# A change to a kernel

A Trainium2 kernel in raw Bass. Each change is traced through the code before it is run; then its result is given, and at the end why.

## The inputs

From the reference program:

~~~python
kernel_name = 'mk_decoder_preln_d1_seqx_r4_fae1e5'
~~~

The reference program's inputs, by name, type and shape:

~~~text
x: float32 [2, 1024, 256]
ctx_768: float32 [2, 154, 192]
L0_attn_Wq: float32 [256, 256]
L0_attn_bq: float32 [256]
L0_attn_Wk: float32 [256, 256]
L0_attn_bk: float32 [256]
L0_attn_Wv: float32 [256, 256]
L0_attn_bv: float32 [256]
L0_attn_Wo: float32 [256, 256]
L0_attn_bo: float32 [256]
L0_xattn_w_q: float32 [256, 1024]
L0_xattn_w_k: float32 [192, 1024]
L0_xattn_w_v: float32 [192, 1024]
L0_xattn_w_o: float32 [1024, 256]
L0_xattn_b_o: float32 [256]
L0_ffn_w_router: float32 [16, 256]
L0_ffn_gate_up_proj: float32 [16, 256, 1024]
L0_ffn_down_proj: float32 [16, 512, 256]
L0_ffn_w_gate: float32 [512, 256]
L0_ffn_w_up: float32 [512, 256]
L0_ffn_w_down: float32 [256, 512]
~~~

## The kernel

This version passes the check below. Parts that the changes do not touch are left out, as marked.

~~~python
from contextlib import ExitStack
import numpy as np
import concourse.bass as bass
from concourse import mybir
F32 = mybir.dt.float32
BF16 = mybir.dt.bfloat16
U32 = mybir.dt.uint32
I32 = mybir.dt.int32
ALU = mybir.AluOpType
ACT = mybir.ActivationFunctionType
AX = mybir.AxisListType
P = 128
B, S, C = 2, 1024, 256
CB = 4
CT = CB * P
NCH = B * S // CT
FC = C // P
NBLK = B * S // P
EPS = 1e-5
NEG = -1.0e30
H, HD = 16, 16
GH = 4
NG = B * H // GH
VW = 32
SELF_SCALE = HD ** -0.5
Q_PART = (0, 0, 0, 1, 1, 2)
K_PART = (0, 1, 2, 0, 1, 0)
NPROD = len(Q_PART)
RUNS = ((0, 3), (3, 2), (5, 1))
KROWS = NPROD * HD
KROWS_M = KROWS + 3
QB = S // P
STEPS = [(qc, kb) for qc in range(S // CT) for kb in [*range(qc * CB, (qc + 1) * CB), *range(qc * CB)]]
NST = len(STEPS)
UNITS = [(h, qb) for h in range(GH) for qb in (0,1,2,3,4,5,6,7)]
NU = len(UNITS)
UNITS_AT = {2: 4, 3: 4, 4: 4, 5: 4, 6: 4, 7: 4, 8: 4, 9: 4}
UNIT_STEPS = list(UNITS_AT)
assert sum(UNITS_AT.values()) == NU
SPLIT_STEP = UNIT_STEPS[-1] + 1
TURN_STEP = (CB + 1, 1)
TURNS = NU + 3
P_SLOTS, S_SLOTS = 8, 3
XH, XD = 16, 64
SK, CD = 154, 192
CK = CD // 2
PAIRS = XH // 2
PK = 2 * SK
KC = 103
NKC = 3
XI = XH * XD
XSCALE = XD ** -0.5
XU = PAIRS * CB
T_LAG, PV_LAG = 3, 5
E, F = 16, 512
FF = F // P
WS = 4
NT = 32
def bcast_rows(v):
    return v.rearrange("(o n) -> o n", o=1).to_broadcast((P, v.shape[0]))
def build(nc, x, ctxT, wq, bq, wk, bk, wv, bv, wo, bo, wqx, wkx, wvx, wox, box, wr, wgu, wdn, wsg, wsu, wsd, out):
    parts_d = nc.dram_tensor("qk_parts", (3, 2, B, C, S), BF16, kind="Internal").ap()
    vx_d = nc.dram_tensor("cross_values", (B, SK, XI), F32, kind="Internal").ap()
    xg_d = nc.dram_tensor("expert_rows_in", (NT * P, C), F32, kind="Internal").ap()
    yg_d = nc.dram_tensor("expert_rows_out", (NT * P, C), F32, kind="Internal").ap()
    with ExitStack() as ctx:
        def sb(name, shape, dt=F32, where=ctx):
            return where.enter_context(nc.sbuf_tensor(name, shape, dt))
        def sem(name):
            return ctx.enter_context(nc.semaphore(name))
        x_all = sb("x_all", [P, NBLK, C])
        ident = sb("ident", [P, P])
# ... lines 73 to 75 left out
        before = sb("before", [P, P], BF16)
        onesb = sb("onesb", [P, P], BF16)
        xn_all = sb("xn_all", [P, NBLK, C])
# ... lines 79 to 87 left out
        wr_s = sb("wr_s", [P, FC, E])
# ... lines 89 to 128 left out
                xnT_all = sb("xnT_all", [P, FC, B * S], F32, late)
                wsg_s = sb("wsg_s", [P, FC, F], F32, late)
                wsu_s = sb("wsu_s", [P, FC, F], F32, late)
                wsd_s = sb("wsd_s", [P, FF, C], F32, late)
        with ExitStack() as moe:
            sgl = sb("sgl", [P, CT], F32, moe)
            shT = sb("shT", [P, FF, CT], F32, moe)
            lg_all = sb("lg_all", [P, NBLK, E], F32, moe)
            mx = sb("mx", [P, NBLK], F32, moe)
            emx = sb("emx", [P, NBLK], F32, moe)
            score = sb("score", [P, NBLK], F32, moe)
# ... lines 140 to 148 left out
            ends = sb("ends", [P, E], F32, moe)
            base_t = sb("base", [P, E], F32, moe)
            posf = sb("posf", [P, NBLK], F32, moe)
            pos = sb("pos", [P, NBLK], U32, moe)
            tno = sb("tno", [1, NT], F32, moe)
            passed = sb("passed", [1, NT, E], F32, moe)
            eotf = sb("eotf", [1, NT], F32, moe)
            eot = sb("eot", [1, NT], I32, moe)
            used = sb("used", [1, NT], F32, moe)
            usedn = sb("usedn", [1, 2], F32, moe)
            filled = sb("filled", [1, 2], I32, moe)
            act_s = [sb(f"act{s}", [P, FF, P], F32, moe) for s in range(2)]
# ... lines 161 to 165 left out
            wdn_s = [sb(f"wdn{s}", [P, FF, C], F32, moe) for s in range(WS)]
        ps = ctx.enter_context(nc.psum_tensor("ps", [P, 8, 512], F32))
        passed_wait = {e: sem(f"passed_{e}") for e in ("dve", "pool", "pe")}
        def wait_apart(eng, name, which, value):
            eng.wait_ge(which, value)
            eng.sem_inc(passed_wait[name], 1)
        class Use:
            def __init__(self, n, slot):
                self.n, self.slot = n, slot
        def use_before(j):
            return Use(j, j % 2)
        def units_of(k):
            first = sum(n for kk, n in UNITS_AT.items() if kk < k)
            return range(first, first + UNITS_AT[k])
        def use_of(g, s, what, u=0, last=False):
            before_out = units_of(TURN_STEP[0])[-1] + 1
            j = {"unit": u + (u >= before_out), "out0": before_out, "max": NU + 1, "out1": NU + 2}[what]
            if last:
                j = {"out0": 0, "out1": 1}[what]
            return Use(g * TURNS + (NU + 1 + j), (NU + 1 + s * TURNS + j) % 2)
        MT_ALL = NU + 1 + (NG - 1) * TURNS + 2 + 2
        class Chain:
            def __init__(self, eng, name):
                self.eng, self.sem, self.base, self.n = eng, sem(name), 0, 0
            def add(self, ins):
                ins.then_inc(self.sem, 1)
                self.n += 1
            def wait(self):
                self.eng.wait_ge(self.sem, self.base + self.n)
            def wait_apart(self, name):
                wait_apart(self.eng, name, self.sem, self.base + self.n)
            def turn(self, i, per):
                self.start, self.per = self.base + self.n, per
                self.base, self.n = i * per + self.start, 0
            def turned(self, turns):
                assert self.n == self.per, (self.n, self.per)
                self.base, self.n = self.start + turns * self.per, 0
# ... lines 203 to 205 left out
        in_cross, in_shared = sem("in_cross"), sem("in_shared")
# ... lines 207 to 221 left out
        ty_ready, yT_ready, wo_done, xn2_ready, box_added = sem("ty_ready"), sem("yT_ready"), sem("wo_done"), sem("xn2_ready"), sem("box_added")
        t2_ready, xnT2_ready = sem("t2_ready"), sem("xnT2_ready")
        vx_free, vx_in = sem("vx_free"), sem("vx_in")
        t3_ready, xnT3_ready = sem("t3_ready"), sem("xnT3_ready")
        var2_ready, rstd2_ready = sem("var2_ready"), sem("rstd2_ready")
        qx_ready, qx_taken = sem("qx_ready"), sem("qx_taken")
        sx_ready, mx_ready, ex_ready, px_ready = sem("sx_ready"), sem("mx_ready"), sem("ex_ready"), sem("px_ready")
# ... lines 229 to 231 left out
        mxl_ready, exp_ready, oh_ready, rank_ready, tno_ready = sem("mxl_ready"), sem("exp_ready"), sem("oh_ready"), sem("rank_ready"), sem("tno_ready")
        xs_ready, pos_ready, eot_ready, scattered = sem("xs_ready"), sem("pos_ready"), sem("eot_ready"), sem("scattered")
        gs_ready, us_ready, gs_silu, hs_ready, us_taken, ds_ready, ds_taken = (sem(n) for n in ("gs_ready", "us_ready", "gs_silu", "hs_ready", "us_taken", "ds_ready", "ds_taken"))
        w_in = [sem(f"w_in{s}") for s in range(WS)]
        xg_in = [sem(f"xg_in{s}") for s in range(WS)]
        te_ready, xgT_ready, ge_ready, ue_ready, silu_ready, he_ready, de_ready, yo_ready = (sem(n) for n in ("te_ready", "xgT_ready", "ge_ready", "ue_ready", "silu_ready", "he_ready", "de_ready", "yo_ready"))
        yo_out = [sem(f"yo_out{s}") for s in range(2)]
# ... lines 239 to 243 left out
        def _(sp):
            def rows(w):
                return w.rearrange("(t p) n -> p t n", p=P)
# ... lines 247 to 265 left out
            def store_parts(b, cc):
                c = b * 2 + cc
                for j, (ready, done) in enumerate(((hi_ready, hi_out), (mid_ready, mid_out), (lo_ready, lo_out))):
                    for qk in range(2):
                        dst = parts_d[j, qk, bass.ds(b, 1), :, bass.ds(cc * CT, CT)].rearrange("o (m p) t -> p (o m) t", p=P)
                        if qk == 0:
                            sp.wait_ge(ready, c + 1)
                        sp.dma_start(dst, qp[:, j, 2 * qk:2 * qk + 2, :]).then_inc(done, 16)
            def load_stacks(g, s):
                for part, st, qk in ((Q_PART, qst, 0), (K_PART, kst, 1)):
                    for j, n in RUNS:
                        if qk == 0:
                            src = parts_d[part[j]:part[j] + 1, qk].to_broadcast((n, B, C, S))
                        else:
                            src = parts_d[part[j]:part[j] + n, qk]
                        src = src.rearrange("a b (g d h) t -> a (b g) d (h t)", h=GH, d=HD)[:, bass.ds(g, 1)]
                        sp.dma_start(st[s][HD * j:HD * (j + n), :, :].rearrange("p h t -> p (h t)"),
                                     src.rearrange("a o d n -> a (o d) n")).then_inc(q_in[s], 16)
            def load_shift(g, s):
                sp.wait_ge(shift_ready, g + 1)
                for j in range(3):
                    sp.dma_start(qst[s][KROWS + j:KROWS + j + 1, :, :].rearrange("o h (b q) -> o (h b) q", q=P),
                                 nmp[:, j, :]).then_inc(shift_in[s], 16)
# ... lines 289 to 294 left out
            sp.sem_inc(lo_out, 32)
            store_parts(0, 0)
            store_parts(0, 1)
            for done in (hi_out, mid_out, lo_out):
                sp.wait_ge(done, 32 * (NCH // 2 + 1))
            load_stacks(0, 0)
            load_stacks(1, 1)
            store_parts(1, 0)
            store_parts(1, 1)
            for done in (hi_out, mid_out, lo_out):
                sp.wait_ge(done, 32 * (NCH + 1))
            load_shift(0, 0)
            load_shift(1, 1)
# ... lines 308 to 331 left out
            def load_tile(t, s):
                e = sp.value_load(eot[0:1, bass.ds(t, 1)], min_val=0, max_val=E - 1)
                row = sp.snap(t)
                sp.dma_start(xg[s][:], xg_d.rearrange("(t p) c -> t p c", p=P)[bass.ds(row, 1)].rearrange("o p c -> (o p) c")).then_inc(xg_in[s], 16)
                sp.dma_start(wgu_s[s][:], wgu[bass.ds(e, 1)].rearrange("o (t p) n -> p (o t) n", p=P)).then_inc(w_in[s], 16)
                sp.dma_start(wdn_s[s][:], wdn[bass.ds(e, 1)].rearrange("o (t p) n -> p (o t) n", p=P)).then_inc(w_in[s], 16)
            for s in range(WS):
                load_tile(s, s)
            with sp.Fori(1, NT // WS) as i:
                for s in range(WS):
                    sp.wait_ge(de_ready, i * WS + (s + 1 - WS))
                    load_tile(i * WS + s, s)
            for n in range(4):
                sp.wait_ge(out_ready, n + 1)
                sp.dma_start(out.rearrange("b (k p) c -> p (b k) c", p=P)[:, 4 * n:4 * n + 4, :], x_all[:, 4 * n:4 * n + 4, :]).then_inc(stored, 16)
            sp.wait_ge(stored, 64)
            for s in range(2):
                sp.wait_ge(yo_out[s], 16 * (NT // 2 + 1))
        @block.gpsimd
        def _(pool):
            chain = Chain(pool, "pool_chain")
            def do(ins):
                chain.add(ins)
                chain.wait()
            def tri(t, op, fill, base=0):
                return pool.affine_select(out=t[:], in_=t[:], compare_op=op, fill=fill, base=base,
                                          pattern=[[-1, P]], channel_multiplier=1)
            def powers(ready, done, turn):
                wait_apart(pool, "pool", ready, turn + 1)
                do(pool.tensor_scalar(vpe[:], mv[:, :, 1], EPS, None, ALU.add))
                pool.tensor_tensor(rstd[:], vpe[:], mhalf[:], ALU.pow).then_inc(done, 1)
# ... lines 363 to 397 left out
            def copy_values(g, s):
                src = v_all[:].rearrange("p b g k n -> p (b g) k n")[:, bass.ds(g, 1)].rearrange("p o k (h d) -> p (o k) h d", h=GH)
                pool.tensor_copy(vp[s][:, :, :, 0:HD], src).then_inc(vp_ready[s], 1)
# ... lines 401 to 410 left out
            for c in range(NCH):
                powers(var2_ready, rstd2_ready, c)
                pool.wait_ge(xn2_ready, c + 1)
                for k in range(c * CB, c * CB + CB):
                    chain.add(pool.tensor_tensor(x_all[:, k, :], x_all[:, k, :], box_s[:], ALU.add))
                chain.wait()
                pool.sem_inc(box_added, 1)
            with pool.Fori(0, NCH) as c:
                chain.turn(c, 1)
                powers(var2_ready, rstd2_ready, c + NCH)
            chain.turned(NCH)
            pool.wait_ge(ox_act, NCH * PAIRS // 2)
            pool.wait_ge(ox_dve, NCH * PAIRS // 2)
            do(pool.iota(em99[:], [[1, E]], base=-99, channel_multiplier=0, allow_small_or_imprecise_dtypes=True))
            do(pool.iota(steps128[:], [[P, NBLK]], base=0, channel_multiplier=0, allow_small_or_imprecise_dtypes=True))
            do(pool.iota(tno[:], [[1, NT]], base=0, channel_multiplier=0, allow_small_or_imprecise_dtypes=True))
            do(pool.memset(ones_e[:], 1.0))
            pool.sem_inc(tno_ready, 1)
            pool.wait_ge(zero_rows, 16 * (2 * NT - E))
            pool.wait_ge(pos_ready, 1)
            for k in range(NBLK):
                pool.wait_ge(xs_ready, k + 1)
                pool.indirect_dma_start(out=xg_d, out_offset=bass.IndirectOffsetOnAxis(ap=pos[:, k:k + 1], axis=0),
                                        in_=xn_all[:, k, :], in_offset=None).then_inc(scattered, 16)
            pool.wait_ge(filled_ready, 1)
            pool.wait_ge(scattered, 16 * NBLK)
            counts = [pool.value_load(filled[0:1, s:s + 1], min_val=16 * (E // 2 + 1), max_val=16 * (NT // 2 + 1)) for s in range(2)]
            for s in range(2):
                wait_apart(pool, "pool", yo_out[s], counts[s])
            for k in range(NBLK):
                pool.indirect_dma_start(out=xn_all[:, k, :], out_offset=None, in_=yg_d,
                                        in_offset=bass.IndirectOffsetOnAxis(ap=pos[:, k:k + 1], axis=0)).then_inc(gathered[k // 4], 16)
            pool.wait_ge(ds_taken, NCH + 1)
            for n in range(4):
# ... lines 445 to 451 left out
        def _(act):
# ... lines 453 to 486 left out
            def copy_output(g, qc):
                act.wait_ge(pv_done, g * NST + ((CB, NST)[qc] + 2))
                act.copy(osb[:, qc, :], ps[:, 7, :]).then_inc(o_copied, 1)
            def steps_from_2(g):
                for k in range(2, NST):
                    exps(g, k)
                    if k == CB:
                        copy_output(g, 0)
# ... lines 495 to 513 left out
            with act.Fori(0, NCH) as c:
# ... lines 515 to 517 left out
                for u in range(XU + PV_LAG + 2):
# ... lines 519 to 534 left out
                    if w % CB == CB - 1 and w > 0 and w // CB % 2 == 0 and w // CB < PAIRS:
                        act.wait_ge(ox_ready, c * PAIRS + (w // CB + 1))
                        act.copy(qT[:, w // CB, :], ps[:, 2, :]).then_inc(ox_act, 1)
            def copy_turned(c):
                act.wait_ge(t3_ready, c + 1)
                act.copy(xnT_all[:, :, c * CT:(c + 1) * CT], ps[:, 4 + c % 2 * 2:6 + c % 2 * 2, :]).then_inc(xnT3_ready, 1)
            def silu_shared(c):
                for m in range(FF):
                    act.wait_ge(gs_ready, c * FF + (m + 1))
                    act.wait_ge(hs_ready, c * FF + (m + 1))
                    act.activation(sgl[:], ps[:, 2, :], ACT.Silu).then_inc(gs_silu, 1)
            for c in range(NCH - 1):
                copy_turned(c)
            silu_shared(0)
            copy_turned(NCH - 1)
            silu_shared(1)
            act.wait_ge(mxl_ready, 1)
            act.activation(emx[:], mx[:], ACT.Exp, scale=-1.0).then_inc(exp_ready, 1)
            with act.Fori(2, NCH) as c:
                silu_shared(c)
            for s in range(2):
                act.sem_inc(yo_out[s], 16)
            act.wait_ge(zero_rows, 16 * (2 * NT - E))
            def put_rows(t, s, i1):
                act.wait_ge(de_ready, t + 1)
                act.wait_ge(yo_out[s], i1 * 16)
                act.copy(yo[s][:], ps[:, 6 + s, 0:C]).then_inc(yo_ready, 1)
                dst = yg_d.rearrange("(t p) c -> t p c", p=P)[bass.ds(t, 1)].rearrange("o p c -> (o p) c")
                act.wait_ge(yo_ready, t + 1)
                act.dma_start(dst, yo[s][:]).then_inc(yo_out[s], 16)
            def silu(t, s):
                act.wait_ge(ge_ready, t + 1)
                act.activation(act_s[s][:], ps[:, 2 + 2 * s, :].rearrange("p (f q) -> p f q", f=FF), ACT.Silu).then_inc(silu_ready, 1)
            silu(0, 0)
            with act.Fori(0, NT // 2 - 1) as i:
                silu(i * 2 + 1, 1)
                put_rows(i * 2, 0, i + 1)
                silu(i * 2 + 2, 0)
                put_rows(i * 2 + 1, 1, i + 1)
            silu(NT - 1, 1)
            put_rows(NT - 2, 0, NT // 2)
            put_rows(NT - 1, 1, NT // 2)
        @block.tensor
        def _(pe):
            def mm(out_, lhsT, rhs, start, stop):
                return pe.matmul(out_, lhsT, rhs, start=start, stop=stop, skip_group_check=True)
            pe.wait_ge(in_ctx, 48)
# ... lines 582 to 596 left out
            def turn_rows(src, bank, done):
                for k in range(CB):
                    for f in range(FC):
                        ins = pe.transpose(ps[:, bank + f, k * P:(k + 1) * P], src(k, f), ident[:])
                ins.then_inc(done, 1)
# ... lines 602 to 632 left out
            def turn_max(use):
                pe.wait_ge(m_taken, use.n + 2)
                pe.transpose(ps[:, 2 * use.slot, 0:P], nmax[:], ident[:]).then_inc(m_ready, 1)
            def turn_output(use, g, qc):
                pe.wait_ge(o_copied, g * 2 + (qc + 2))
                pe.wait_ge(m_taken, use.n + 1)
                for k in range(CB):
                    ins = pe.transpose(ps[:, 2 * use.slot, k * P:(k + 1) * P], osb[:, qc, k * P:(k + 1) * P], ident[:])
                ins.then_inc(m_ready, 1)
# ... lines 642 to 673 left out
            def first_steps(g, s, i1):
                pe.wait_ge(vp_ready[s], i1)
                pe.wait_ge(shift_in[s], i1 * 48)
                scores(g, s, 0)
# ... lines 678 to 683 left out
                        def some(h):
                            for u in units[len(units) * h // GH:len(units) * (h + 1) // GH]:
                                max_unit(use_of(g, s, "unit", u), 1 - s, u)
# ... lines 687 to 714 left out
            def project(c):
                pe.wait_ge(yT_ready, c + 1)
                for k in range(CB):
                    for f in range(FC):
                        ins = mm(ps[:, 2 + c % 2 * 2 + k // 2, k % 2 * C:(k % 2 + 1) * C], yT[c % 2][:, f, k * P:(k + 1) * P], wo_s[:, f, :], f == 0, f == FC - 1)
                ins.then_inc(wo_done, 1)
            def turn_normed(c):
                pe.wait_ge(xn2_ready, c + 1)
                if c >= 1:
                    pe.wait_ge(xnT2_ready, c)
                turn_rows(lambda k, f: xn_all[:, c * CB + k, f * P:(f + 1) * P], 6, t2_ready)
# ... lines 726 to 782 left out
            def turn_for_moe(c):
                pe.wait_ge(xn3_ready, c + 1)
                if c >= 2:
                    pe.wait_ge(xnT3_ready, c - 1)
                turn_rows(lambda k, f: xn_all[:, c * CB + k, f * P:(f + 1) * P], 4 + c % 2 * 2, t3_ready)
            def shared_expert(c):
                for m in range(FF):
                    pe.wait_ge(gs_silu, c * FF + (m + 1))
                    for f in range(FC):
                        ins = mm(ps[:, 2, :], wsg_s[:, f, m * P:(m + 1) * P], xnT_all[:, f, bass.ds(c * CT, CT)], f == 0, f == FC - 1)
                    ins.then_inc(gs_ready, 1)
                    pe.wait_ge(us_taken, c * FF + (m + 1))
                    for f in range(FC):
                        ins = mm(ps[:, 3, :], wsu_s[:, f, m * P:(m + 1) * P], xnT_all[:, f, bass.ds(c * CT, CT)], f == 0, f == FC - 1)
                    ins.then_inc(us_ready, 1)
                pe.wait_ge(us_taken, c * FF + (FF + 1))
                pe.wait_ge(ds_taken, c + 1)
                for k in range(CB):
                    for m in range(FF):
                        ins = mm(ps[:, 4 + k // 2, k % 2 * C:(k % 2 + 1) * C], shT[:, m, k * P:(k + 1) * P], wsd_s[:, m, :], m == 0, m == FF - 1)
                ins.then_inc(ds_ready, 1)
            for c in range(NCH - 1):
                turn_for_moe(c)
            pe.wait_ge(in_shared, 48)
            pe.wait_ge(xnT3_ready, NCH - 1)
            shared_expert(0)
            turn_for_moe(NCH - 1)
            pe.wait_ge(x2_ready, NCH + 1)
            pe.wait_ge(xnT3_ready, NCH)
            for k in range(NBLK):
                for f in range(FC):
                    ins = mm(ps[:, 0, k * E:(k + 1) * E], xnT_all[:, f, k * P:(k + 1) * P], wr_s[:, f, :], f == 0, f == FC - 1)
            ins.then_inc(lg_ready, 1)
            shared_expert(1)
            pe.wait_ge(oh_ready, 1)
# ... lines 818 to 826 left out
            def turn_tile(t, s, i1):
                pe.wait_ge(xg_in[s], i1 * 16)
                for f in range(FC):
                    ins = pe.transpose(ps[:, s % 2, f * P:(f + 1) * P], xg[s][:, f * P:(f + 1) * P], ident[:])
                ins.then_inc(te_ready, 1)
            def gate_up(t, s, i1):
                pe.wait_ge(w_in[s], i1 * 32)
                pe.wait_ge(xgT_ready, t + 1)
                for half, done in ((0, ge_ready), (1, ue_ready)):
                    for m in range(FF):
                        for f in range(FC):
                            ins = mm(ps[:, 2 + 2 * (s % 2) + half, m * P:(m + 1) * P], wgu_s[s][:, f, half * F + m * P:half * F + (m + 1) * P],
                                     xgT[s % 2][:, f, :], f == 0, f == FC - 1)
                    ins.then_inc(done, 1)
            def down(t, s):
                pe.wait_ge(he_ready, t + 1)
                for m in range(FF):
                    ins = mm(ps[:, 6 + s % 2, 0:C], hT[s % 2][:, m, :], wdn_s[s][:, m, :], m == 0, m == FF - 1)
                ins.then_inc(de_ready, 1)
# ... lines 846 to 848 left out
            turn_tile(1, 1, 1)
            def tile(t, s, i):
                gate_up(t + 1, (s + 1) % WS, i + 1 + (s + 1) // WS)
                down(t, s)
                turn_tile(t + 2, (s + 2) % WS, i + 1 + (s + 2) // WS)
            with pe.Fori(0, NT // WS - 1) as i:
                for s in range(WS):
                    tile(i * WS + s, s, i)
            i = NT // WS - 1
            for s in range(WS - 2):
                tile(i * WS + s, s, i)
            gate_up(NT - 1, WS - 1, NT // WS)
            down(NT - 2, WS - 2)
            down(NT - 1, WS - 1)
        @block.vector
        def _(dve):
            chain = Chain(dve, "dve_chain")
            def do(ins):
                chain.add(ins)
                chain.wait()
            def norm(block_of, out_of, var, rst, done, turn):
                for k in range(CB):
                    ins = dve.bn_stats(stats[:, k, :], block_of(k))
                    chain.add(ins)
                chain.wait_apart("dve")
                for k in range(CB):
                    ins = dve.bn_aggr(mv[:, k, :], stats[:, k, :])
                ins.then_inc(var, 1)
                dve.wait_ge(rst, turn + 1)
                for k in range(CB):
                    for o in out_of(k):
                        ins = dve.tensor_scalar(o, block_of(k), mv[:, k, 0:1], rstd[:, k:k + 1], ALU.subtract, ALU.mult)
                ins.then_inc(done, 1)
# ... lines 882 to 937 left out
            def take_output(use, i, s, qc):
                dve.wait_ge(m_ready, use.n + 1)
                o = ps[:, 2 * use.slot, :].rearrange("p (k h w) -> p k h w", k=CB, h=GH)
                do(dve.reciprocal(rsum[:, qc], o[:, :, :, HD:HD + 1]))
                dst = y_tok[:, bass.ds(i, 1), qc * CB:(qc + 1) * CB, s * GH * HD:(s + 1) * GH * HD].rearrange("p o k (h d) -> p (o k) h d", h=GH)
                dve.tensor_tensor(dst, o[:, :, :, 0:HD], rsum[:, qc].to_broadcast((P, CB, GH, HD)), ALU.mult).then_inc(m_taken, 1)
# ... lines 944 to 976 left out
                def rows(k):
                    return x_all[:, bass.ds(c * CB + k, 1), :].rearrange("p o c -> p (o c)")
# ... lines 979 to 1008 left out
                norm(rows, lambda k: [xn_all[:, bass.ds(c * CB + k, 1), :].rearrange("p o c -> p (o c)")],
                     var2_ready, rstd2_ready, xn3_ready, c + NCH)
            chain.turned(NCH)
            dve.sem_inc(hs_ready, 1)
            dve.sem_inc(us_taken, 1)
            dve.sem_inc(ds_taken, 1)
            dve.sem_inc(gs_silu, 1)
            def gate_shared(c):
                for m in range(FF):
                    dve.wait_ge(gs_silu, c * FF + (m + 2))
                    dve.wait_ge(us_ready, c * FF + (m + 1))
                    dve.tensor_tensor(shT[:, m, :], sgl[:], ps[:, 3, :], ALU.mult).then_inc(us_taken, 1)
                    dve.wait_ge(us_taken, c * FF + (m + 2))
                    dve.sem_inc(hs_ready, 1)
                dve.wait_ge(ds_ready, c + 1)
                xc = x_all[:, bass.ds(c * CB, CB), :]
                do(dve.tensor_tensor(xc, xc, ps[:, 4:6, :].rearrange("p a (k c) -> p (a k) c", k=2), ALU.add))
                dve.sem_inc(ds_taken, 1)
            gate_shared(0)
            dve.wait_ge(tno_ready, 1)
            dve.wait_ge(lg_ready, 1)
            do(dve.tensor_copy(lg_all[:], ps[:, 0, 0:NBLK * E].rearrange("p (k e) -> p k e", e=E)))
            shape = (P, NBLK, E)
            def per_block(t):
                return t[:].rearrange("p (k o) -> p k o", o=1).to_broadcast(shape)
            def per_expert(t):
                return t[:].rearrange("p (o e) -> p o e", o=1).to_broadcast(shape)
# ... lines 1036 to 1040 left out
            do(dve.tensor_tensor(onehot[:], per_expert(em99), per_block(pick), ALU.is_equal))
            dve.tensor_copy(onehotb[:], onehot[:]).then_inc(oh_ready, 1)
            gate_shared(1)
            dve.wait_ge(rank_ready, 1)
            do(dve.tensor_tensor(over[:], ps[:, 1, 0:E].rearrange("p (e o) -> p e o", o=1).to_broadcast((P, E, NBLK)),
                                 steps128[:].rearrange("p (o k) -> p o k", o=1).to_broadcast((P, E, NBLK)), ALU.is_gt))
            do(dve.tensor_reduce(tiles[:], over[:], AX.X, ALU.add))
            do(dve.tensor_tensor_scan(ends[:], ones_e[:], tiles[:], 0.0, ALU.mult, ALU.add))
            do(dve.tensor_tensor(passed[:], ends[0:1, :].rearrange("p (o e) -> p o e", o=1).to_broadcast((1, NT, E)),
                                 tno[:].rearrange("p (t o) -> p t o", o=1).to_broadcast((1, NT, E)), ALU.is_le))
            do(dve.tensor_reduce(eotf[:], passed[:], AX.X, ALU.add))
            do(dve.tensor_scalar(eotf[:], eotf[:], float(E - 1), None, ALU.min))
            dve.tensor_copy(eot[:], eotf[:]).then_inc(eot_ready, 1)
            do(dve.tensor_tensor(base_t[:], ends[:], tiles[:], ALU.subtract))
            do(dve.tensor_scalar(base_t[:], base_t[:], float(P), None, ALU.mult))
            do(dve.tensor_tensor(cand[:], ps[:, 0, 0:NBLK * E].rearrange("p (k e) -> p k e", e=E), per_expert(base_t), ALU.add))
            do(dve.tensor_tensor(cand[:], cand[:], onehot[:], ALU.mult))
            do(dve.tensor_reduce(posf[:], cand[:], AX.X, ALU.add))
            dve.tensor_copy(pos[:], posf[:]).then_inc(pos_ready, 1)
            do(dve.tensor_tensor(used[:], ends[0:1, E - 1:E].to_broadcast((1, NT)), tno[:], ALU.is_gt))
            do(dve.tensor_reduce(usedn[:], used[:].rearrange("o (i s) -> o s i", s=2), AX.X, ALU.add))
            do(dve.tensor_scalar(usedn[:], usedn[:], 16.0, 16.0, ALU.mult, ALU.add))
            dve.tensor_copy(filled[:], usedn[:]).then_inc(filled_ready, 1)
            dve.wait_ge(exp_ready, 1)
            do(dve.tensor_scalar(score[:], emx[:], 1.0, None, ALU.add))
            do(dve.reciprocal(score[:], score[:]))
            for k in range(NBLK):
                dve.tensor_scalar(xn_all[:, k, :], xn_all[:, k, :], score[:, k:k + 1], None, ALU.mult).then_inc(xs_ready, 1)
            with dve.Fori(0, NCH - 2) as i:
                chain.turn(i, 1)
                gate_shared(i + 2)
            chain.turned(NCH - 2)
            def take_rows(t, s):
                dve.wait_ge(te_ready, t + 1)
                dve.tensor_copy(xgT[s][:], ps[:, s, 0:C].rearrange("p (f q) -> p f q", f=FC)).then_inc(xgT_ready, 1)
            def gated(t, s):
                dve.wait_ge(silu_ready, t + 1)
                dve.wait_ge(ue_ready, t + 1)
                dve.tensor_tensor(hT[s][:], act_s[s][:], ps[:, 3 + 2 * s, :].rearrange("p (f q) -> p f q", f=FF), ALU.mult).then_inc(he_ready, 1)
# ... lines 1080 to 1084 left out
                take_rows(i * 2 + 2, 0)
                gated(i * 2 + 2, 0)
                take_rows(i * 2 + 3, 1)
            gated(NT - 1, 1)
_OUT = ("out_dram", (B, S, C))
def kernel(**inputs):
    import concourse.bacc as bacc
    from concourse.bass_utils import run_bass_kernel_spmd
    def a(name):
        return np.asarray(inputs[name])
    def by_group(w):
        return w.reshape(-1, H // GH, GH, HD).swapaxes(-1, -2).reshape(w.shape)
    arrays = {
        "x": a("x"), "ctxT": a("ctx_768").transpose(2, 0, 1).reshape(CD, B * SK),
        "wq": by_group(a("L0_attn_Wq")), "bq": by_group(a("L0_attn_bq")),
        "wk": by_group(a("L0_attn_Wk")), "bk": by_group(a("L0_attn_bk")),
        "wv": a("L0_attn_Wv"), "bv": a("L0_attn_bv"), "wo": a("L0_attn_Wo"), "bo": a("L0_attn_bo"),
        "wqx": a("L0_xattn_w_q"), "wkx": a("L0_xattn_w_k"), "wvx": a("L0_xattn_w_v"), "wox": a("L0_xattn_w_o"), "box": a("L0_xattn_b_o"),
        "wr": a("L0_ffn_w_router").T, "wgu": a("L0_ffn_gate_up_proj"), "wdn": a("L0_ffn_down_proj"),
        "wsg": a("L0_ffn_w_gate").T, "wsu": a("L0_ffn_w_up").T, "wsd": a("L0_ffn_w_down").T,
    }
    arrays = {k: np.ascontiguousarray(v) for k, v in arrays.items()}
    nc = bacc.Bacc("TRN2", target_bir_lowering=False, num_devices=1)
    aps = {k: nc.dram_tensor(k + "_dram", v.shape, mybir.dt.from_np(v.dtype), kind="ExternalInput").ap() for k, v in arrays.items()}
    out = nc.dram_tensor(_OUT[0], _OUT[1], F32, kind="ExternalOutput").ap()
    build(nc, **aps, out=out)
    r = run_bass_kernel_spmd(nc, [{k + "_dram": v for k, v in arrays.items()}], core_ids=[0])
    return np.asarray(r.results[0][_OUT[0]])
~~~

## The check

Each version is built for the chip and then run in the instruction-level simulator with its race detector on. The run must end, and the outputs must be finite and agree with the reference within bounds. A version can fail by a data race, a semaphore race, a deadlock, NaN or inf, wrong values, a read of memory that it has not written, or a refusal by the build. The simulator fills memory that was never written with NaN and refuses most reads of bytes that still belong to an earlier tile.

## Change 1, to the kernel above

~~~diff
--- before.py
+++ after.py
@@ -4,6 +4,7 @@
 from concourse import mybir
 F32 = mybir.dt.float32
 BF16 = mybir.dt.bfloat16
+F32R = mybir.dt.float32r
 U32 = mybir.dt.uint32
 I32 = mybir.dt.int32
 ALU = mybir.AluOpType
@@ -55,7 +56,9 @@
 E, F = 16, 512
 FF = F // P
 WS = 4
-NT = 32
+NT = B * S // P + E - 1
+NTT = NT + NT % 2
+assert NT % 2 == 1 and NT % WS == WS - 1
 def bcast_rows(v):
     return v.rearrange("(o n) -> o n", o=1).to_broadcast((P, v.shape[0]))
 def build(nc, x, ctxT, wq, bq, wk, bk, wv, bv, wo, bo, wqx, wkx, wvx, wox, box, wr, wgu, wdn, wsg, wsu, wsd, out):
@@ -130,9 +133,18 @@
                 wsg_s = sb("wsg_s", [P, FC, F], F32, late)
                 wsu_s = sb("wsu_s", [P, FC, F], F32, late)
                 wsd_s = sb("wsd_s", [P, FF, C], F32, late)
+                wsg_h, wsg_l = sb("wsg_h", [P, FC, F], F32R, late), sb("wsg_l", [P, FC, F], F32R, late)
+                wsu_h, wsu_l = sb("wsu_h", [P, FC, F], F32R, late), sb("wsu_l", [P, FC, F], F32R, late)
+                wsd_h, wsd_l = sb("wsd_h", [P, FF, C], F32R, late), sb("wsd_l", [P, FF, C], F32R, late)
+                wr_hl = sb("wr_hl", [P, FC, 2 * E], F32R, late)
         with ExitStack() as moe:
-            sgl = sb("sgl", [P, CT], F32, moe)
-            shT = sb("shT", [P, FF, CT], F32, moe)
+            sgl = sb("sgl", [P, 2, CT], F32, moe)
+            prod = sb("prod", [P, 2, CT], F32, moe)
+            shT_h = sb("shT_h", [P, FF, CT], F32R, moe)
+            shT_l = sb("shT_l", [P, FF, CT], F32R, moe)
+            xnT_h = sb("xnT_h", [P, FC, B * S], F32R, moe)
+            xnT_l = sb("xnT_l", [P, FC, B * S], F32R, moe)
+            lgT = sb("lgT", [2 * E, B * S], F32, moe)
             lg_all = sb("lg_all", [P, NBLK, E], F32, moe)
             mx = sb("mx", [P, NBLK], F32, moe)
             emx = sb("emx", [P, NBLK], F32, moe)
@@ -150,11 +162,11 @@
             base_t = sb("base", [P, E], F32, moe)
             posf = sb("posf", [P, NBLK], F32, moe)
             pos = sb("pos", [P, NBLK], U32, moe)
-            tno = sb("tno", [1, NT], F32, moe)
-            passed = sb("passed", [1, NT, E], F32, moe)
-            eotf = sb("eotf", [1, NT], F32, moe)
-            eot = sb("eot", [1, NT], I32, moe)
-            used = sb("used", [1, NT], F32, moe)
+            tno = sb("tno", [1, NTT], F32, moe)
+            passed = sb("passed", [1, NTT, E], F32, moe)
+            eotf = sb("eotf", [1, NTT], F32, moe)
+            eot = sb("eot", [1, NTT], I32, moe)
+            used = sb("used", [1, NTT], F32, moe)
             usedn = sb("usedn", [1, 2], F32, moe)
             filled = sb("filled", [1, 2], I32, moe)
             act_s = [sb(f"act{s}", [P, FF, P], F32, moe) for s in range(2)]
@@ -222,7 +234,10 @@
         ty_ready, yT_ready, wo_done, xn2_ready, box_added = sem("ty_ready"), sem("yT_ready"), sem("wo_done"), sem("xn2_ready"), sem("box_added")
         t2_ready, xnT2_ready = sem("t2_ready"), sem("xnT2_ready")
         vx_free, vx_in = sem("vx_free"), sem("vx_in")
-        t3_ready, xnT3_ready = sem("t3_ready"), sem("xnT3_ready")
+        ws_split = sem("ws_split")
+        lgT_ready, lgT_taken, score_ready = sem("lgT_ready"), sem("lgT_taken"), sem("score_ready")
+        t3_ready, xnT3_ready, xnT3l_ready = sem("t3_ready"), sem("xnT3_ready"), sem("xnT3l_ready")
+        prod_ready, shh_ready, shl_ready = sem("prod_ready"), sem("shh_ready"), sem("shl_ready")
         var2_ready, rstd2_ready = sem("var2_ready"), sem("rstd2_ready")
         qx_ready, qx_taken = sem("qx_ready"), sem("qx_taken")
         sx_ready, mx_ready, ex_ready, px_ready = sem("sx_ready"), sem("mx_ready"), sem("ex_ready"), sem("px_ready")
@@ -295,12 +310,12 @@
             sp.sem_inc(lo_out, 32)
             store_parts(0, 0)
             store_parts(0, 1)
+            store_parts(1, 0)
             for done in (hi_out, mid_out, lo_out):
-                sp.wait_ge(done, 32 * (NCH // 2 + 1))
+                sp.wait_ge(done, 32 * (NCH // 2 + 2))
             load_stacks(0, 0)
+            store_parts(1, 1)
             load_stacks(1, 1)
-            store_parts(1, 0)
-            store_parts(1, 1)
             for done in (hi_out, mid_out, lo_out):
                 sp.wait_ge(done, 32 * (NCH + 1))
             load_shift(0, 0)
@@ -336,17 +351,22 @@
                 sp.dma_start(wgu_s[s][:], wgu[bass.ds(e, 1)].rearrange("o (t p) n -> p (o t) n", p=P)).then_inc(w_in[s], 16)
                 sp.dma_start(wdn_s[s][:], wdn[bass.ds(e, 1)].rearrange("o (t p) n -> p (o t) n", p=P)).then_inc(w_in[s], 16)
             for s in range(WS):
+                if s == WS - 1:
+                    sp.wait_ge(ds_taken, NCH + 1)
                 load_tile(s, s)
             with sp.Fori(1, NT // WS) as i:
                 for s in range(WS):
                     sp.wait_ge(de_ready, i * WS + (s + 1 - WS))
                     load_tile(i * WS + s, s)
+            for t in range(NT // WS * WS, NT):
+                sp.wait_ge(de_ready, t + 1 - WS)
+                load_tile(t, t % WS)
             for n in range(4):
                 sp.wait_ge(out_ready, n + 1)
                 sp.dma_start(out.rearrange("b (k p) c -> p (b k) c", p=P)[:, 4 * n:4 * n + 4, :], x_all[:, 4 * n:4 * n + 4, :]).then_inc(stored, 16)
             sp.wait_ge(stored, 64)
             for s in range(2):
-                sp.wait_ge(yo_out[s], 16 * (NT // 2 + 1))
+                sp.wait_ge(yo_out[s], 16 * ((NT + 1 - s) // 2 + 1))
         @block.gpsimd
         def _(pool):
             chain = Chain(pool, "pool_chain")
@@ -415,6 +435,13 @@
                     chain.add(pool.tensor_tensor(x_all[:, k, :], x_all[:, k, :], box_s[:], ALU.add))
                 chain.wait()
                 pool.sem_inc(box_added, 1)
+            pool.wait_ge(in_shared, 48)
+            for w, h, l in ((wsg_s, wsg_h, wsg_l), (wsu_s, wsu_h, wsu_l), (wsd_s, wsd_h, wsd_l)):
+                do(pool.tensor_copy(h[:], w[:]))
+                chain.add(pool.tensor_tensor(l[:], w[:], h[:].bitcast(F32), ALU.subtract))
+            do(pool.tensor_copy(wr_hl[:, :, 0:E], wr_s[:]))
+            do(pool.tensor_tensor(wr_hl[:, :, E:2 * E], wr_s[:], wr_hl[:, :, 0:E].bitcast(F32), ALU.subtract))
+            pool.sem_inc(ws_split, 1)
             with pool.Fori(0, NCH) as c:
                 chain.turn(c, 1)
                 powers(var2_ready, rstd2_ready, c + NCH)
@@ -423,7 +450,7 @@
             pool.wait_ge(ox_dve, NCH * PAIRS // 2)
             do(pool.iota(em99[:], [[1, E]], base=-99, channel_multiplier=0, allow_small_or_imprecise_dtypes=True))
             do(pool.iota(steps128[:], [[P, NBLK]], base=0, channel_multiplier=0, allow_small_or_imprecise_dtypes=True))
-            do(pool.iota(tno[:], [[1, NT]], base=0, channel_multiplier=0, allow_small_or_imprecise_dtypes=True))
+            do(pool.iota(tno[:], [[1, NTT]], base=0, channel_multiplier=0, allow_small_or_imprecise_dtypes=True))
             do(pool.memset(ones_e[:], 1.0))
             pool.sem_inc(tno_ready, 1)
             pool.wait_ge(zero_rows, 16 * (2 * NT - E))
@@ -434,7 +461,7 @@
                                         in_=xn_all[:, k, :], in_offset=None).then_inc(scattered, 16)
             pool.wait_ge(filled_ready, 1)
             pool.wait_ge(scattered, 16 * NBLK)
-            counts = [pool.value_load(filled[0:1, s:s + 1], min_val=16 * (E // 2 + 1), max_val=16 * (NT // 2 + 1)) for s in range(2)]
+            counts = [pool.value_load(filled[0:1, s:s + 1], min_val=16 * (E // 2 + 1), max_val=16 * (NTT // 2 + 1)) for s in range(2)]
             for s in range(2):
                 wait_apart(pool, "pool", yo_out[s], counts[s])
             for k in range(NBLK):
@@ -537,19 +564,30 @@
                         act.copy(qT[:, w // CB, :], ps[:, 2, :]).then_inc(ox_act, 1)
             def copy_turned(c):
                 act.wait_ge(t3_ready, c + 1)
-                act.copy(xnT_all[:, :, c * CT:(c + 1) * CT], ps[:, 4 + c % 2 * 2:6 + c % 2 * 2, :]).then_inc(xnT3_ready, 1)
+                act.copy(xnT_h[:, :, c * CT:(c + 1) * CT], ps[:, 4 + c % 2 * 2:6 + c % 2 * 2, :]).then_inc(xnT3_ready, 1)
             def silu_shared(c):
-                for m in range(FF):
-                    act.wait_ge(gs_ready, c * FF + (m + 1))
-                    act.wait_ge(hs_ready, c * FF + (m + 1))
-                    act.activation(sgl[:], ps[:, 2, :], ACT.Silu).then_inc(gs_silu, 1)
-            for c in range(NCH - 1):
+                for m in range(FF + 1):
+                    if m < FF:
+                        act.wait_ge(gs_ready, c * FF + (m + 1))
+                        act.wait_ge(hs_ready, c * FF + (m + 1))
+                        act.activation(sgl[:, m % 2, :], ps[:, (2, 6)[m % 2], :], ACT.Silu).then_inc(gs_silu, 1)
+                    if m >= 1:
+                        act.wait_ge(prod_ready, c * FF + m)
+                        act.copy(shT_h[:, m - 1, :], prod[:, (m - 1) % 2, :]).then_inc(shh_ready, 1)
+            for c in range(2):
                 copy_turned(c)
             silu_shared(0)
-            copy_turned(NCH - 1)
+            for c in range(2, NCH):
+                copy_turned(c)
+            for n in range(2):
+                act.wait_ge(lgT_ready, 2 * n + 2)
+                act.copy(lgT[:, 2 * n * CT:2 * (n + 1) * CT], ps[0:2 * E, 2 * n:2 * n + 2, :]).then_inc(lgT_taken, 1)
             silu_shared(1)
             act.wait_ge(mxl_ready, 1)
             act.activation(emx[:], mx[:], ACT.Exp, scale=-1.0).then_inc(exp_ready, 1)
+            act.wait_ge(score_ready, 1)
+            for k in range(NBLK):
+                act.activation(xn_all[:, k, :], xn_all[:, k, :], ACT.Copy, scale=score[:, k:k + 1]).then_inc(xs_ready, 1)
             with act.Fori(2, NCH) as c:
                 silu_shared(c)
             for s in range(2):
@@ -566,14 +604,12 @@
                 act.wait_ge(ge_ready, t + 1)
                 act.activation(act_s[s][:], ps[:, 2 + 2 * s, :].rearrange("p (f q) -> p f q", f=FF), ACT.Silu).then_inc(silu_ready, 1)
             silu(0, 0)
-            with act.Fori(0, NT // 2 - 1) as i:
+            with act.Fori(0, NT // 2) as i:
                 silu(i * 2 + 1, 1)
                 put_rows(i * 2, 0, i + 1)
                 silu(i * 2 + 2, 0)
                 put_rows(i * 2 + 1, 1, i + 1)
-            silu(NT - 1, 1)
-            put_rows(NT - 2, 0, NT // 2)
-            put_rows(NT - 1, 1, NT // 2)
+            put_rows(NT - 1, 0, NT // 2 + 1)
         @block.tensor
         def _(pe):
             def mm(out_, lhsT, rhs, start, stop):
@@ -783,35 +819,54 @@
             def turn_for_moe(c):
                 pe.wait_ge(xn3_ready, c + 1)
                 if c >= 2:
-                    pe.wait_ge(xnT3_ready, c - 1)
+                    pe.wait_ge(xnT3l_ready, c - 1)
                 turn_rows(lambda k, f: xn_all[:, c * CB + k, f * P:(f + 1) * P], 4 + c % 2 * 2, t3_ready)
             def shared_expert(c):
+                xh = xnT_h[:, :, bass.ds(c * CT, CT)]
+                xl = xnT_l[:, :, bass.ds(c * CT, CT)]
+                def by_parts(out_, parts, start, stop):
+                    for n, (a, b_) in enumerate(parts):
+                        ins = mm(out_, a, b_, start and n == 0, stop and n == 2)
+                    return ins
                 for m in range(FF):
                     pe.wait_ge(gs_silu, c * FF + (m + 1))
                     for f in range(FC):
-                        ins = mm(ps[:, 2, :], wsg_s[:, f, m * P:(m + 1) * P], xnT_all[:, f, bass.ds(c * CT, CT)], f == 0, f == FC - 1)
+                        wh, wl = wsg_h[:, f, m * P:(m + 1) * P], wsg_l[:, f, m * P:(m + 1) * P]
+                        ins = by_parts(ps[:, (2, 6)[m % 2], :], ((wh, xh[:, f, :]), (wh, xl[:, f, :]), (wl, xh[:, f, :])), f == 0, f == FC - 1)
                     ins.then_inc(gs_ready, 1)
                     pe.wait_ge(us_taken, c * FF + (m + 1))
                     for f in range(FC):
-                        ins = mm(ps[:, 3, :], wsu_s[:, f, m * P:(m + 1) * P], xnT_all[:, f, bass.ds(c * CT, CT)], f == 0, f == FC - 1)
+                        wh, wl = wsu_h[:, f, m * P:(m + 1) * P], wsu_l[:, f, m * P:(m + 1) * P]
+                        ins = by_parts(ps[:, (3, 7)[m % 2], :], ((wh, xh[:, f, :]), (wh, xl[:, f, :]), (wl, xh[:, f, :])), f == 0, f == FC - 1)
                     ins.then_inc(us_ready, 1)
-                pe.wait_ge(us_taken, c * FF + (FF + 1))
                 pe.wait_ge(ds_taken, c + 1)
-                for k in range(CB):
-                    for m in range(FF):
-                        ins = mm(ps[:, 4 + k // 2, k % 2 * C:(k % 2 + 1) * C], shT[:, m, k * P:(k + 1) * P], wsd_s[:, m, :], m == 0, m == FF - 1)
+                for m in range(FF):
+                    pe.wait_ge(shl_ready, c * FF + (m + 1))
+                    for k in range(CB):
+                        h, l = (t[:, m, k * P:(k + 1) * P] for t in (shT_h, shT_l))
+                        ins = by_parts(ps[:, 4 + k // 2, k % 2 * C:(k % 2 + 1) * C],
+                                       ((h, wsd_h[:, m, :]), (h, wsd_l[:, m, :]), (l, wsd_h[:, m, :])),
+                                       m == 0 and k % 2 == 0, m == FF - 1)
                 ins.then_inc(ds_ready, 1)
-            for c in range(NCH - 1):
+            for c in range(2):
                 turn_for_moe(c)
-            pe.wait_ge(in_shared, 48)
-            pe.wait_ge(xnT3_ready, NCH - 1)
+            pe.wait_ge(ws_split, 1)
+            pe.wait_ge(xnT3l_ready, 2)
             shared_expert(0)
-            turn_for_moe(NCH - 1)
+            pe.wait_ge(ds_taken, 2)
+            for c in range(2, NCH):
+                turn_for_moe(c)
             pe.wait_ge(x2_ready, NCH + 1)
-            pe.wait_ge(xnT3_ready, NCH)
+            for c in range(NCH):
+                pe.wait_ge(xnT3l_ready, c + 1)
+                rows = slice(c * CT, (c + 1) * CT)
+                for f in range(FC):
+                    mm(ps[0:2 * E, c, :], wr_hl[:, f, :], xnT_h[:, f, rows], f == 0, f == FC - 1)
+                    ins = mm(ps[0:E, c, :], wr_hl[:, f, 0:E], xnT_l[:, f, rows], False, f == FC - 1)
+                ins.then_inc(lgT_ready, 1)
+            pe.wait_ge(lgT_taken, 2)
             for k in range(NBLK):
-                for f in range(FC):
-                    ins = mm(ps[:, 0, k * E:(k + 1) * E], xnT_all[:, f, k * P:(k + 1) * P], wr_s[:, f, :], f == 0, f == FC - 1)
+                ins = pe.transpose(ps[:, 0, k * 2 * E:(k + 1) * 2 * E], lgT[:, k * P:(k + 1) * P], ident[0:2 * E, 0:2 * E])
             ins.then_inc(lg_ready, 1)
             shared_expert(1)
             pe.wait_ge(oh_ready, 1)
@@ -851,15 +906,15 @@
                 gate_up(t + 1, (s + 1) % WS, i + 1 + (s + 1) // WS)
                 down(t, s)
                 turn_tile(t + 2, (s + 2) % WS, i + 1 + (s + 2) // WS)
-            with pe.Fori(0, NT // WS - 1) as i:
+            with pe.Fori(0, NT // WS) as i:
                 for s in range(WS):
                     tile(i * WS + s, s, i)
-            i = NT // WS - 1
-            for s in range(WS - 2):
-                tile(i * WS + s, s, i)
-            gate_up(NT - 1, WS - 1, NT // WS)
-            down(NT - 2, WS - 2)
-            down(NT - 1, WS - 1)
+            for t in range(NT // WS * WS, NT):
+                if t + 1 < NT:
+                    gate_up(t + 1, (t + 1) % WS, (t + 1) // WS + 1)
+                down(t, t % WS)
+                if t + 2 < NT:
+                    turn_tile(t + 2, (t + 2) % WS, (t + 2) // WS + 1)
         @block.vector
         def _(dve):
             chain = Chain(dve, "dve_chain")
@@ -1009,25 +1064,42 @@
                 norm(rows, lambda k: [xn_all[:, bass.ds(c * CB + k, 1), :].rearrange("p o c -> p (o c)")],
                      var2_ready, rstd2_ready, xn3_ready, c + NCH)
             chain.turned(NCH)
-            dve.sem_inc(hs_ready, 1)
-            dve.sem_inc(us_taken, 1)
+            dve.sem_inc(hs_ready, 2)
+            dve.sem_inc(us_taken, 2)
             dve.sem_inc(ds_taken, 1)
-            dve.sem_inc(gs_silu, 1)
+            dve.sem_inc(gs_silu, 2)
             def gate_shared(c):
-                for m in range(FF):
-                    dve.wait_ge(gs_silu, c * FF + (m + 2))
-                    dve.wait_ge(us_ready, c * FF + (m + 1))
-                    dve.tensor_tensor(shT[:, m, :], sgl[:], ps[:, 3, :], ALU.mult).then_inc(us_taken, 1)
-                    dve.wait_ge(us_taken, c * FF + (m + 2))
-                    dve.sem_inc(hs_ready, 1)
+                for m in range(FF + 1):
+                    if m < FF:
+                        if m >= 2:
+                            dve.wait_ge(shl_ready, c * FF + (m - 1))
+                        dve.wait_ge(gs_silu, c * FF + (m + 3))
+                        dve.wait_ge(us_ready, c * FF + (m + 1))
+                        dve.tensor_tensor(prod[:, m % 2, :], sgl[:, m % 2, :], ps[:, (3, 7)[m % 2], :], ALU.mult).then_inc(us_taken, 1)
+                        dve.wait_ge(us_taken, c * FF + (m + 3))
+                        dve.sem_inc(hs_ready, 1)
+                        dve.sem_inc(prod_ready, 1)
+                    if m >= 1:
+                        dve.wait_ge(shh_ready, c * FF + m)
+                        dve.tensor_tensor(shT_l[:, m - 1, :], prod[:, (m - 1) % 2, :], shT_h[:, m - 1, :].bitcast(F32), ALU.subtract).then_inc(shl_ready, 1)
                 dve.wait_ge(ds_ready, c + 1)
                 xc = x_all[:, bass.ds(c * CB, CB), :]
                 do(dve.tensor_tensor(xc, xc, ps[:, 4:6, :].rearrange("p a (k c) -> p (a k) c", k=2), ALU.add))
                 dve.sem_inc(ds_taken, 1)
+            def turned_low(c):
+                dve.wait_ge(xnT3_ready, c + 1)
+                dve.tensor_tensor(xnT_l[:, :, c * CT:(c + 1) * CT], ps[:, 4 + c % 2 * 2:6 + c % 2 * 2, :],
+                                  xnT_h[:, :, c * CT:(c + 1) * CT].bitcast(F32), ALU.subtract).then_inc(xnT3l_ready, 1)
+            turned_low(0)
+            turned_low(1)
             gate_shared(0)
+            turned_low(2)
+            turned_low(3)
             dve.wait_ge(tno_ready, 1)
             dve.wait_ge(lg_ready, 1)
-            do(dve.tensor_copy(lg_all[:], ps[:, 0, 0:NBLK * E].rearrange("p (k e) -> p k e", e=E)))
+            lg2 = ps[:, 0, 0:2 * NBLK * E].rearrange("p (k h e) -> p k h e", h=2, e=E)
+            do(dve.tensor_copy(lg_all[:], lg2[:, :, 0, :]))
+            do(dve.tensor_tensor(lg_all[:], lg_all[:], lg2[:, :, 1, :], ALU.add))
             shape = (P, NBLK, E)
             def per_block(t):
                 return t[:].rearrange("p (k o) -> p k o", o=1).to_broadcast(shape)
@@ -1041,13 +1113,16 @@
             do(dve.tensor_tensor(onehot[:], per_expert(em99), per_block(pick), ALU.is_equal))
             dve.tensor_copy(onehotb[:], onehot[:]).then_inc(oh_ready, 1)
             gate_shared(1)
+            dve.wait_ge(exp_ready, 1)
+            do(dve.tensor_scalar(score[:], emx[:], 1.0, None, ALU.add))
+            dve.reciprocal(score[:], score[:]).then_inc(score_ready, 1)
             dve.wait_ge(rank_ready, 1)
             do(dve.tensor_tensor(over[:], ps[:, 1, 0:E].rearrange("p (e o) -> p e o", o=1).to_broadcast((P, E, NBLK)),
                                  steps128[:].rearrange("p (o k) -> p o k", o=1).to_broadcast((P, E, NBLK)), ALU.is_gt))
             do(dve.tensor_reduce(tiles[:], over[:], AX.X, ALU.add))
             do(dve.tensor_tensor_scan(ends[:], ones_e[:], tiles[:], 0.0, ALU.mult, ALU.add))
-            do(dve.tensor_tensor(passed[:], ends[0:1, :].rearrange("p (o e) -> p o e", o=1).to_broadcast((1, NT, E)),
-                                 tno[:].rearrange("p (t o) -> p t o", o=1).to_broadcast((1, NT, E)), ALU.is_le))
+            do(dve.tensor_tensor(passed[:], ends[0:1, :].rearrange("p (o e) -> p o e", o=1).to_broadcast((1, NTT, E)),
+                                 tno[:].rearrange("p (t o) -> p t o", o=1).to_broadcast((1, NTT, E)), ALU.is_le))
             do(dve.tensor_reduce(eotf[:], passed[:], AX.X, ALU.add))
             do(dve.tensor_scalar(eotf[:], eotf[:], float(E - 1), None, ALU.min))
             dve.tensor_copy(eot[:], eotf[:]).then_inc(eot_ready, 1)
@@ -1057,15 +1132,10 @@
             do(dve.tensor_tensor(cand[:], cand[:], onehot[:], ALU.mult))
             do(dve.tensor_reduce(posf[:], cand[:], AX.X, ALU.add))
             dve.tensor_copy(pos[:], posf[:]).then_inc(pos_ready, 1)
-            do(dve.tensor_tensor(used[:], ends[0:1, E - 1:E].to_broadcast((1, NT)), tno[:], ALU.is_gt))
+            do(dve.tensor_tensor(used[:], ends[0:1, E - 1:E].to_broadcast((1, NTT)), tno[:], ALU.is_gt))
             do(dve.tensor_reduce(usedn[:], used[:].rearrange("o (i s) -> o s i", s=2), AX.X, ALU.add))
             do(dve.tensor_scalar(usedn[:], usedn[:], 16.0, 16.0, ALU.mult, ALU.add))
             dve.tensor_copy(filled[:], usedn[:]).then_inc(filled_ready, 1)
-            dve.wait_ge(exp_ready, 1)
-            do(dve.tensor_scalar(score[:], emx[:], 1.0, None, ALU.add))
-            do(dve.reciprocal(score[:], score[:]))
-            for k in range(NBLK):
-                dve.tensor_scalar(xn_all[:, k, :], xn_all[:, k, :], score[:, k:k + 1], None, ALU.mult).then_inc(xs_ready, 1)
             with dve.Fori(0, NCH - 2) as i:
                 chain.turn(i, 1)
                 gate_shared(i + 2)
@@ -1085,7 +1155,9 @@
                 take_rows(i * 2 + 2, 0)
                 gated(i * 2 + 2, 0)
                 take_rows(i * 2 + 3, 1)
-            gated(NT - 1, 1)
+            gated(NT - 2, 1)
+            take_rows(NT - 1, 0)
+            gated(NT - 1, 0)
 _OUT = ("out_dram", (B, S, C))
 def kernel(**inputs):
     import concourse.bacc as bacc
~~~

### Trace

1. Hunks in order.
   - `F32R`; `NT` 32 to 31; `NTT` = 32.
   - SBUF: `wsg_h` to `wsd_l` and `wr_hl` in `late`; `sgl` and new `prod` with two slots; `shT_h/l`, `xnT_h/l`, `lgT` in `moe`; the tile-number rows become `NTT` long.
   - Semaphores: eight new, such as `ws_split`, `lgT_ready`, `score_ready`, `xnT3l_ready`, `prod_ready`, `shh_ready`, `shl_ready`.
   - SP: `store_parts(1, 0)` before the first stack load, `store_parts(1, 1)` before the second; a `ds_taken` wait before tile slot 3; a three-tile tail; new final counts.
   - Pool: weight split, `iota` over `NTT`, maximum of `counts` now from `NTT`.
   - ACT: `xnT_h` copies, two-slot silu with an `shT_h` copy, logit copy, score scaling, tile loop.
   - PE: three-part products, banks 6 and 7 added, reordered turns, logits in banks 0 to 3 then transposed into bank 0, tile tail.
   - DVE: `prod`, low parts, logit sum, score moved, tile tail.

2. Stores to `parts_d`. Can the first wait pass early? `32 * (NCH // 2 + 2)` is 128: the initial 32 plus three chunks of 32. The fourth chunk's stores are issued behind the wait, so only all three satisfy it. Groups 0 and 1 lie in batch 0 (`(b g)` with four groups), while the moved stores write batch 1. No DRAM overlap.

3. Weight split. `pool.wait_ge(in_shared, 48)` covers three loads. Each `do(pool.tensor_copy(h[:], w[:]))` completes before its subtraction reads `h[:].bitcast(F32)`. The last `do` waits on the whole chain, hence `ws_split` follows every write. All operands are SBUF, legal for Pool. PE waits `ws_split` in place of the removed `in_shared` wait. The wait for `wr_s` and the issue of the shared loads are left out. If those loads depended on cross progress needing the later `powers`, Pool would stall; no printed line shows this.

4. Turned chunks. PE puts chunk 0 in banks 4,5 and chunk 1 in 6,7. ACT writes `xnT_h`; DVE waits `xnT3_ready` and subtracts from PSUM with one PSUM input, so the two engines do not read a bank together. PE waits `xnT3l_ready` 2 before `shared_expert(0)`, which frees 4 to 7. Chunks 2 and 3 follow `ds_taken` 2; DVE raised that after reading 4,5, and `ds_ready` required every `shl_ready`, hence every silu and product from banks 6,7. Could the shared expert touch banks cross attention still uses? PE's first `gs_silu` wait is met only by `dve.sem_inc(gs_silu, 2)`, after DVE's cross loop.

5. Gate and up slots. `gs_silu`, `us_taken` and `hs_ready` start at 2. For c = 0: m = 0 needs 1, m = 1 needs 2, m = 2 needs 3, i.e. the first silu has left bank 2. DVE's `m + 3` at m = 0 is 3: the first silu is done. At c = 1, m = 0 PE needs 5: silu m = 2 of chunk 0 is done, the last in bank 2. At c = 3, m = 3 DVE needs 18 = 2 + 16. ACT's first increment needs PE's `gs_ready`, itself behind DVE's initial increments, so these cannot swap.

6. Does the skewed pipeline lock? ACT runs silu 0, silu 1, then waits `prod_ready` 1. DVE makes prod 0 after silu 0, prod 1 after silu 1, then waits `shh_ready` 1, which ACT supplies. At m = 2 DVE first waits `shl_ready` 1, just raised by its own subtraction, so `prod[0]` has been read by both readers. At the last trip ACT copies part 3 and DVE subtracts it; PE gets `shl_ready` 4. Next chunk's `shT_h` overwrite follows a `prod` made after `ds_ready`. Progress continues.

7. Down accumulation. Is `m == 0 and k % 2 == 0` enough for a start? In bank 4, k = 0 starts and clears the bits over the whole 2 KiB bank; k = 1 then finds its columns clear and overwrites. The Trainium skill describes this idiom for groups on disjoint columns: first flag only on the first matmul issued there. Later m add. Bank 5 does likewise with k = 2, 3. Results are correct.

8. Logits. Banks 0 to 3 take chunks 0 to 3. The first matmul writes 32 rows; the second adds `xnT_l` into rows 0 to 15 with bits set. ACT copies banks 0,1 at `lgT_ready` 2 while PE fills 2,3: different banks. After `lgT_taken` 2, sixteen transposes of [32,128] fill 512 columns of bank 0; `ident[0:2 * E, 0:2 * E]` is 32 by 32. DVE splits `(k h e)` and adds h = 1 with one PSUM input. `xnT_all` has lost its printed readers.

9. Score. DVE writes `score` and raises `score_ready`; ACT waits it after `emx`. DVE waits `exp_ready` after `gate_shared(1)`, which ACT reaches after `silu_shared(1)`: no cycle. ACT scales `xn_all`; its PE readers finished before `t3_ready`. The removed DVE block took its `exp_ready` wait along to the new place. Pool still waits `xs_ready`.

10. Tile tail, NT = 31. Sixteen full blocks and fifteen partial excesses give at most 31 tiles. SP loads 28, 29, 30 into slots 0, 1, 2 after `de_ready` 25, 26, 27. PE's loop ends at t = 27 with gate 28 and turn 29; the tail gates 29 and 30 with count 8. The counts match eight loads in those slots. ACT's 15 trips cover silu through 30 and rows through 29, then tile 30 with `yo_out[0]` 256. Final counts 272 and 256 match 16 and 15 stores plus the initial 16. DVE's middle loop is left out; its printed tail gates 29, takes 30, gates 30. `down(30)` needs silu 30, behind ACT's read of bank 6 for tile 28. `counts` peaks at 272, its maximum. The zeroing loops behind `zero_rows` are left out.

11. Space and reuse. The total cannot be formed. `moe` opens after the `late` block, so slot reuse is plausible; the new `ds_taken` wait protects slot 3 from the split weights. Is ACT's early `xnT_h` write dangerous to cross buffers? `t3_ready` comes after all PE cross work, and ACT's own loop is over; DVE has only its residual and norm left, whose `stats`, `mv` and `rstd` are declared in omitted lines.

12. No failing line appears. The riskiest new access is `xnT_h` placed over earlier buffers, closed on the printed side by `act.wait_ge(t3_ready, c + 1)`; the three-part accumulation is closed by the single start per bank. The remaining risk is unseen layout and the gate on the shared loads. The forecast is a pass.

Verdict before the run: it passes the check (chance of passing: 73 in 100).

### Result

The version passed the check.

## Why change 1 passed

A near version was refused by the build:

~~~text
ValueError: I-794 (InstTensorTensor): ins[0], tensor 'ps', is in PSUM, which the Pool engine (nc.gpsimd) cannot read or write, and the compiler refuses it. Issue this instruction on nc.vector or nc.scalar, or give it a tensor in SBUF
  line 1168, in kernel: build(nc, **aps, out=out)
  line 369, in build: @block.gpsimd
  line 452, in _: turned_low(0)
  line 450, in turned_low: pool.tensor_tensor(xnT_l[:, :, c * CT:(c + 1) * CT], ps[:, 4 + c % 2 * 2:6 + c % 2 * 2, :],
~~~

From that version to this one (the hunks that bear on the fault; 10 others are left out):

~~~diff
--- before.py
+++ after.py
@@ -436,22 +437,14 @@
                 pool.sem_inc(box_added, 1)
             pool.wait_ge(in_shared, 48)
-            for w, h in ((wsg_s, wsg_h), (wsu_s, wsu_h), (wsd_s, wsd_h)):
+            for w, h, l in ((wsg_s, wsg_h, wsg_l), (wsu_s, wsu_h, wsu_l), (wsd_s, wsd_h, wsd_l)):
                 do(pool.tensor_copy(h[:], w[:]))
-                chain.add(pool.tensor_tensor(low(w[:]), w[:], h[:].bitcast(F32), ALU.subtract))
+                chain.add(pool.tensor_tensor(l[:], w[:], h[:].bitcast(F32), ALU.subtract))
             do(pool.tensor_copy(wr_hl[:, :, 0:E], wr_s[:]))
             do(pool.tensor_tensor(wr_hl[:, :, E:2 * E], wr_s[:], wr_hl[:, :, 0:E].bitcast(F32), ALU.subtract))
             pool.sem_inc(ws_split, 1)
-            with pool.Fori(0, NCH - 1) as c:
+            with pool.Fori(0, NCH) as c:
                 chain.turn(c, 1)
                 powers(var2_ready, rstd2_ready, c + NCH)
-            chain.turned(NCH - 1)
-            def turned_low(c):
-                pool.wait_ge(xnT3_ready, c + 1)
-                pool.tensor_tensor(xnT_l[:, :, c * CT:(c + 1) * CT], ps[:, 4 + c % 2 * 2:6 + c % 2 * 2, :],
-                                   xnT_all[:, :, c * CT:(c + 1) * CT], ALU.subtract).then_inc(xnT3l_ready, 1)
-            turned_low(0)
-            powers(var2_ready, rstd2_ready, 2 * NCH - 1)
-            for c in range(1, NCH):
-                turned_low(c)
+            chain.turned(NCH)
             pool.wait_ge(ox_act, NCH * PAIRS // 2)
             pool.wait_ge(ox_dve, NCH * PAIRS // 2)
@@ -1079,5 +1087,13 @@
                 do(dve.tensor_tensor(xc, xc, ps[:, 4:6, :].rearrange("p a (k c) -> p (a k) c", k=2), ALU.add))
                 dve.sem_inc(ds_taken, 1)
+            def turned_low(c):
+                dve.wait_ge(xnT3_ready, c + 1)
+                dve.tensor_tensor(xnT_l[:, :, c * CT:(c + 1) * CT], ps[:, 4 + c % 2 * 2:6 + c % 2 * 2, :],
+                                  xnT_h[:, :, c * CT:(c + 1) * CT].bitcast(F32), ALU.subtract).then_inc(xnT3l_ready, 1)
+            turned_low(0)
+            turned_low(1)
             gate_shared(0)
+            turned_low(2)
+            turned_low(3)
             dve.wait_ge(tno_ready, 1)
             dve.wait_ge(lg_ready, 1)
~~~

The easiest place to break is the low part of the turned rows, because `xnT_l` is formed straight from a PSUM operand. Here `turned_low` sits on DVE: `dve.tensor_tensor(xnT_l[:, :, c * CT:(c + 1) * CT], ps[:, 4 + c % 2 * 2:6 + c % 2 * 2, :], ...)`, with one PSUM input and `xnT_h` in SBUF. The near version issued the corresponding subtraction, from the same PSUM banks but with `xnT_all` as the SBUF operand, as `pool.tensor_tensor`, and the build refused it: "is in PSUM, which the Pool engine (nc.gpsimd) cannot read or write". Message and Trainium skill agree on the rule: GpSimd has no PSUM access.

The Pool work that remains in the change, the weight split, has only SBUF operands.

The move also needs ordering. `dve.wait_ge(xnT3_ready, c + 1)` puts the read after ACT's copy from the same banks, and `pe.wait_ge(xnT3l_ready, c - 1)` keeps chunk c's transposes off a bank pair until chunk c - 2 has been subtracted. `pe.wait_ge(ds_taken, 2)` keeps chunks 2 and 3 out of banks 4 to 7 until the first shared expert is finished. The near run ended at the build, so its values and ordering were not run.

On a chip. No chip run of this version is shown, and a pass in the simulator leaves that open.

The trace in hindsight. Step 4 decided it: it put the subtraction on DVE with one PSUM input and traced banks 4 to 7 through `xnT3l_ready` and `ds_taken`. It did not say that Pool would have been refused there; step 3 checked Pool's operands for the split only. The counts in steps 2, 5 and 10 (128, 18, 272 and 256) recount correctly. Steps 3, 10 and 11 left the shared loads, the zeroing loops and the layout to omitted lines. The pass settles for the simulator that those loads arrive, that the space suffices and that the `xnT_h` placement raises no reported race.

To carry over. When a subtraction that reads matmul or transpose results is placed on an engine, check each operand's memory first: a PSUM operand rules out Pool. Then check that the chosen engine's read is ordered against the other reader and the next writer of those banks.
